# Finish stage: row scaling gathered onto one engine, with an eighth PSUM bank in the rotation and a new order of the statistics pipeline

A Trainium2 kernel in raw Bass, reviewed for correctness before it was run.

## The reference

~~~python
import numpy as np
import jax
import jax.numpy as jnp
def _softmax(x, axis=-1):
    return jax.nn.softmax(x, axis=axis)
def _gelu(x):
    return jax.nn.gelu(x, approximate=True)
def _silu(x):
    return jax.nn.silu(x)
def _sigmoid(x):
    return jax.nn.sigmoid(x)
def _layernorm(x, axis=-1, eps=1e-05):
    m = jnp.mean(x, axis=axis, keepdims=True)
    v = jnp.var(x, axis=axis, keepdims=True)
    return (x - m) / jnp.sqrt(v + eps)
def _scatter_add(tgt, idx, src, axis=0):
    return tgt.at[idx].add(src)
def _segment_sum(src, seg, n):
    return jax.ops.segment_sum(src, seg, n)
kernel_name = 'mk_gnn_resnorm_d2_gnn_r32_c5f608'
def setup_inputs(seed: int=0):
    np.random.seed(seed)
    _w = jnp.asarray
    def _rec_inputs():
        import jax
        import jax.numpy as jnp
        _gk = jax.random.key(seed)
        x = -0.0002117 + 1 * jax.random.normal(jax.random.fold_in(_gk, 1), (10000, 512), jnp.float32)
        src = jax.random.randint(jax.random.fold_in(_gk, 2), (5000,), 0, 10000, jnp.int32)
        dst = jnp.minimum((10000 * jax.random.uniform(jax.random.fold_in(_gk, 3), (5000,)) ** 2.0).astype(jnp.int32), 9999)
        _o = jnp.argsort(dst, stable=True)
        src = src[_o]
        dst = dst[_o]
        edge_attr_512 = -8.16379e-05 + 0.999858 * jax.random.normal(jax.random.fold_in(_gk, 12), (5000, 512), jnp.float32)
        return (x, src, dst, edge_attr_512)
    x, src, dst, edge_attr_512 = _rec_inputs()
    def _L0_gnn_setup():
        import jax, jax.numpy as jnp
        import numpy as np
        N_NODES = 50000
        EMBED_DIM = 512
        N_EDGES = 25000
        NEG_SLOPE = 0.01
        key = jax.random.key(seed)
        k1, k2, k3 = jax.random.split(key, 3)
        X = jax.random.normal(k1, (N_NODES, EMBED_DIM), dtype=jnp.float32)
        W = jax.random.normal(k2, (EMBED_DIM, EMBED_DIM), dtype=jnp.float32) / np.sqrt(EMBED_DIM)
        b = jnp.zeros((EMBED_DIM,), dtype=jnp.float32)
        edge_index = jax.random.randint(k3, (2, N_EDGES), 0, N_NODES, dtype=jnp.int32)
        return {'X': X, 'W': W, 'b': b, 'edge_index': edge_index}
    _L0_gnn_all = _L0_gnn_setup()
    _L0_gnn_in = {k: v for k, v in _L0_gnn_all.items() if k in ('W', 'b')}
    del _L0_gnn_all
    def _L1_gnn_setup():
        import jax, jax.numpy as jnp
        import numpy as np
        N = 50000
        E = 6250
        IN = 512
        H = 8
        D = 64
        EPS = 1e-05
        def _xavier(k, out_f, in_f):
            std = float(np.sqrt(2.0 / (in_f + out_f)))
            return jax.random.normal(k, (out_f, in_f), dtype=jnp.float32) * std
        key = jax.random.key(seed)
        ks = jax.random.split(key, 10)
        z = jnp.zeros((H * D,), jnp.float32)
        return {'node_feat': jax.random.normal(ks[0], (N, IN), dtype=jnp.float32), 'edge_feat': jax.random.normal(ks[1], (E, IN), dtype=jnp.float32), 'src': jax.random.randint(ks[2], (E,), 0, N), 'dst': jax.random.randint(ks[3], (E,), 0, N), 'Wq': _xavier(ks[4], H * D, IN), 'bq': z, 'Wr': _xavier(ks[5], H * D, 3 * IN), 'br': z, 'Wk': _xavier(ks[6], H * D, H * D), 'bk': z, 'Wv': _xavier(ks[7], H * D, H * D), 'bv': z, 'Wo': _xavier(ks[8], H * D, H * D), 'bo': z, 'gamma': jnp.ones((IN,), jnp.float32), 'beta': jnp.zeros((IN,), jnp.float32)}
    _L1_gnn_all = _L1_gnn_setup()
    _L1_gnn_in = {k: v for k, v in _L1_gnn_all.items() if k in ('Wq', 'bq', 'Wr', 'br', 'Wk', 'bk', 'Wv', 'bv', 'Wo', 'bo', 'gamma', 'beta')}
    del _L1_gnn_all
    return {'x': x, 'src': src, 'dst': dst, 'edge_attr_512': edge_attr_512, 'L0_gnn_W': _L0_gnn_in['W'], 'L0_gnn_b': _L0_gnn_in['b'], 'L1_gnn_Wq': _L1_gnn_in['Wq'], 'L1_gnn_bq': _L1_gnn_in['bq'], 'L1_gnn_Wr': _L1_gnn_in['Wr'], 'L1_gnn_br': _L1_gnn_in['br'], 'L1_gnn_Wk': _L1_gnn_in['Wk'], 'L1_gnn_bk': _L1_gnn_in['bk'], 'L1_gnn_Wv': _L1_gnn_in['Wv'], 'L1_gnn_bv': _L1_gnn_in['bv'], 'L1_gnn_Wo': _L1_gnn_in['Wo'], 'L1_gnn_bo': _L1_gnn_in['bo'], 'L1_gnn_gamma': _L1_gnn_in['gamma'], 'L1_gnn_beta': _L1_gnn_in['beta']}
def reference(x, src, dst, edge_attr_512, L0_gnn_W, L0_gnn_b, L1_gnn_Wq, L1_gnn_bq, L1_gnn_Wr, L1_gnn_br, L1_gnn_Wk, L1_gnn_bk, L1_gnn_Wv, L1_gnn_bv, L1_gnn_Wo, L1_gnn_bo, L1_gnn_gamma, L1_gnn_beta):
    import jax
    import jax.numpy as jnp
    def _L0_gnn_ref(X, W, b, edge_index):
        import jax, jax.numpy as jnp
        import numpy as np
        N_NODES = 50000
        EMBED_DIM = 512
        N_EDGES = 25000
        NEG_SLOPE = 0.01
        N = X.shape[0]
        loop = jnp.arange(N, dtype=edge_index.dtype)
        src = jnp.concatenate([edge_index[0], loop])
        dst = jnp.concatenate([edge_index[1], loop])
        deg = jax.ops.segment_sum(jnp.ones_like(dst, dtype=X.dtype), dst, num_segments=N)
        dinv = jnp.where(deg > 0, jax.lax.rsqrt(deg), 0.0)
        norm = dinv[src] * dinv[dst]
        H = X @ W
        msgs = H[src] * norm[:, None]
        out = jax.ops.segment_sum(msgs, dst, num_segments=N) + b
        return jnp.where(out >= 0, out, NEG_SLOPE * out)
    def _L1_gnn_ref(node_feat, edge_feat, src, dst, Wq, bq, Wr, br, Wk, bk, Wv, bv, Wo, bo, gamma, beta):
        import jax, jax.numpy as jnp
        import numpy as np
        N = 50000
        E = 6250
        IN = 512
        H = 8
        D = 64
        EPS = 1e-05
        def _xavier(k, out_f, in_f):
            std = float(np.sqrt(2.0 / (in_f + out_f)))
            return jax.random.normal(k, (out_f, in_f), dtype=jnp.float32) * std
        n = node_feat.shape[0]
        e = edge_feat.shape[0]
        scaler = 1.0 / np.sqrt(D)
        x_cat = jnp.concatenate([node_feat[src], node_feat[dst], edge_feat], axis=-1)
        r = x_cat @ Wr.T + br
        q = (node_feat @ Wq.T + bq).reshape(n, H, D)
        k = (r @ Wk.T + bk).reshape(e, H, D)
        v = (r @ Wv.T + bv).reshape(e, H, D)
        a = jnp.einsum('ehd,ehd->eh', q[dst], k) * scaler
        amax = jax.ops.segment_max(a, dst, num_segments=n)
        ae = jnp.exp(a - amax[dst])
        asum = jax.ops.segment_sum(ae, dst, num_segments=n)
        attn = ae / asum[dst]
        m = v * attn[..., None]
        out = jax.ops.segment_sum(m, dst, num_segments=n).reshape(n, H * D)
        out = out @ Wo.T + bo
        out = node_feat + out
        mean = out.mean(axis=0)
        var = jnp.mean(jnp.square(out - mean), axis=0)
        out = (out - mean) * jax.lax.rsqrt(var + EPS) * gamma + beta
        return out
    edge_index = jnp.stack([src, dst])
    x = _layernorm(x + _L0_gnn_ref(x, L0_gnn_W, L0_gnn_b, edge_index), axis=-1)
    x = _layernorm(x + _L1_gnn_ref(x, edge_attr_512, src, dst, L1_gnn_Wq, L1_gnn_bq, L1_gnn_Wr, L1_gnn_br, L1_gnn_Wk, L1_gnn_bk, L1_gnn_Wv, L1_gnn_bv, L1_gnn_Wo, L1_gnn_bo, L1_gnn_gamma, L1_gnn_beta), axis=-1)
    return x
_drawn_inputs = setup_inputs
def setup_inputs(seed=0):
    import zlib
    import numpy as np
    out = dict(_drawn_inputs(seed))
    spreads = {'L0_gnn_b': (0.0, 0.1),
     'L1_gnn_bq': (0.0, 0.8),
     'L1_gnn_br': (0.0, 0.415),
     'L1_gnn_bk': (0.0, 0.8),
     'L1_gnn_bv': (0.0, 0.412),
     'L1_gnn_bo': (0.0, 0.8),
     'L1_gnn_gamma': (1.0, 0.2),
     'L1_gnn_beta': (0.0, 0.1)}
    factors = {}
    for name, (base, spread) in spreads.items():
        noise = np.random.default_rng([zlib.crc32(name.encode()), seed]).standard_normal(out[name].shape)
        drawn = base * np.exp(spread * noise) if base else spread * noise
        out[name] = jnp.asarray(drawn.astype(out[name].dtype))
    for name, factor in factors.items():
        out[name] = (out[name] * factor).astype(out[name].dtype)
    return out
~~~

## The kernel before

This version passed the check below.

Parts that the change does not touch are left out, as marked.

~~~python
from contextlib import ExitStack
import concourse.bass as bass
from concourse import mybir
F32 = mybir.dt.float32
F32R = mybir.dt.float32r
BF16 = mybir.dt.bfloat16
I32 = mybir.dt.int32
ALU = mybir.AluOpType
ACT = mybir.ActivationFunctionType
AX = mybir.AxisListType
P = 128
N = 10000
E = 5000
D = 512
H = 8
K = D // P
NT = -(-N // P)
NP = NT * P
ET = -(-E // P)
EP = ET * P
BE = 2 * P
NB = EP // BE
LAST = N - (NT - 1) * P
BITS = 7
EPS = 1e-5
NEG_SLOPE = 0.01
START = -1e30
WR_EDGE, W0, WR_SRC, WR_DST, WQ, WK, WV, WO = range(8)
NW = 8
WH = K * D // 2
EARLY = 8
PIECE = 128
HOMES = 12
# ... lines 34 to 61 left out
def gnn_kernel(nc, x, dst_in, src_in, eid_in, ea, weights, br, bv, rows, out):
# ... lines 63 to 65 left out
    def dram(name, shape, dt):
        return nc.dram_tensor(name, shape, dt, kind="Internal").ap()
# ... lines 68 to 77 left out
    with ExitStack() as whole:
        def sem(name, ctx=whole):
            return ctx.enter_context(nc.semaphore(name))
        def sb(ctx, name, shape, dt=F32):
            return ctx.enter_context(nc.sbuf_tensor(name, shape, dt))
        def banks(ctx, name, n=8):
            return [ctx.enter_context(nc.psum_tensor(f"{name}{i}", [P, 512], F32)) for i in range(n)]
# ... lines 85 to 200 left out
def prologue_stage(nc, g):
    sb, sem = g.sb, g.sem
    R = 4
    RP = 4
    PRE = 11
    LATE = 4
    with ExitStack() as ctx:
# ... lines 208 to 228 left out
        WORSE, SUMMED, IN_PSUM, FLAG = 1, 2, 3, 4
# ... lines 230 to 233 left out
        FLOATS, COLUMNS, HOT, HISTOGRAM, CNT, ROOT, DINV = 1, 2, 4, 5, 6, 7, 8
        idx_ok, cum_ok = sem("gather_columns_ready"), sem("prefix_in_psum")
        start_ok, stored, goes_in, dinv_out = sem("start_ready"), sem("pads_stored"), sem("goes_loaded"), sem("dinv_stored")
        ONES, EPSILON, IDENTITY, TABLES, ZERO = 1, 2, 3, 6, 7
# ... lines 238 to 248 left out
        RUNS, ENDS, CARRIED, CARRY_TURNED, COUNTED, TURNED, DEGREES, ROOTS, DINV_DST = 2, 4, 5, 6, 7, 8, 9, 10, 11
# ... lines 250 to 453 left out
    def gpsimd_program(pool):
# ... lines 455 to 467 left out
        nc.gpsimd.iota(ix.iota_row[:], [[1, P]], base=0, channel_multiplier=0, allow_small_or_imprecise_dtypes=True).then_inc(const_ok, 1)
        nc.gpsimd.iota(ix.none_at[:], [[0, NT]], base=EP, channel_multiplier=1, allow_small_or_imprecise_dtypes=True).then_inc(const_ok, 1)
        nc.gpsimd.memset(ix.zero[:], 0.0).then_inc(const_ok, 1)
        pool.wait_ge(flag_step, FLAG)
        flag = pool.value_load(ix.unsorted_i[0:1, 0:1], min_val=0, max_val=EP)
        with pool.If(flag > 0):
            pool.wait_ge(copied, 48)
            nc.gpsimd.dma_start(ix.dst_row[:], g.dst_in[0:EP, :].rearrange("e c -> (e c)").unsqueeze(0).to_broadcast([P, EP])).then_inc(count_in, 16)
            for i, of in enumerate((g.dst_in, g.src_in, g.eid_in)):
                nc.gpsimd.dma_start(ix.cols[:, i, :], of[0:EP, :].rearrange("(t p) c -> p (t c)", p=P), allow_slow_non_contiguous=True).then_inc(count_in, 16)
            nc.gpsimd.iota(ix.place_row[:], [[1, EP]], base=0, channel_multiplier=0, allow_small_or_imprecise_dtypes=True).then_inc(counted, 1)
            pool.wait_ge(rank_ok, 1)
            with pool.Fori(0, ET) as t:
                nc.gpsimd.tensor_copy(ix.put[:, 0:3], ix.cols[:, :, bass.ds(t, 1)].rearrange("p c t -> p (c t)")).then_inc(put_ok, 1)
                nc.gpsimd.tensor_copy(ix.put[:, 3:4], ix.rank[:, bass.ds(t, 1)]).then_inc(put_ok, 1)
                wait_alone(pool, put_ok, 2 * t + 2, g.passed)
                for i, to in enumerate((g.sdst, g.ssrc, g.seid)):
                    nc.gpsimd.indirect_dma_start(out=to, out_offset=bass.IndirectOffsetOnAxis(ap=ix.put[:, 3:4], axis=0), in_=ix.put[:, i:i + 1], in_offset=None).then_inc(put_out, 16)
                pool.wait_ge(put_out, 48 * t + 48)
        nc.gpsimd.engine_nop().then_inc(ordered, 1)
# ... lines 488 to 500 left out
        for t in range(R):
            nc.gpsimd.indirect_dma_start(out=g.node_sum[:, t, :], out_offset=None, in_=g.sum_table,
                                         in_offset=bass.IndirectOffsetOnAxis(ap=g.last_edge[:, t:t + 1], axis=0)).then_inc(g.sum_in[t], 16)
    def tensor_program(pe):
        def turn_tables():
# ... lines 506 to 534 left out
        pe.wait_ge(flag_step, SUMMED)
        pe.matmul(ps_x[0][0:1, 0:1], ix.worse_row[:], g.ones[0:ET, 0:1], start=True, stop=True).then_inc(flag_step, 1)
        edge_part(0)
        edge_part(1)
# ... lines 539 to 546 left out
        for i in range(2):
            pe.transpose(ps_back[1][0:1, i * P:i * P + ET], count[:, i, P - 1:P], g.ident[0:ET, 0:ET]).then_inc(deg_step, 1)
        edge_part(5)
        pe.wait_ge(index_step, CNT)
        pe.matmul(ps_x[0][:, 0:NT], ix.upper[:], ix.cnt[:], start=True, stop=True).then_inc(cum_ok, 1)
        pe.matmul(ps_x[1][:, 0:NT], g.ones[:], ix.cnt[:], start=True, stop=True).then_inc(cum_ok, 1)
        pe.wait_ge(deg_step, CARRIED)
        pe.transpose(ps_back[0][0:ET, 0:1], carried[:, 0:ET], g.ident[0:1, 0:1]).then_inc(deg_step, 1)
        edge_part(6)
        pe.wait_ge(deg_step, COUNTED)
        pe.transpose(ps_back[1][:, 0:ET], count[:, 0, :], g.ident[0:ET, 0:ET]).then_inc(deg_step, 1)
        edge_part(7)
        edge_part(8)
# ... lines 560 to 584 left out
    def vector_program(dve):
# ... lines 586 to 613 left out
        with dve.If(flag > 0):
# ... lines 615 to 618 left out
            with dve.Fori(0, ET) as t:
                v.tensor_scalar(ix.one_row[:], ix.dst_row[:], ix.cols_f[:, 0, bass.ds(t, 1)], 0.0, ALU.is_lt, ALU.add,
                                accum_out=ix.less[:, 0, bass.ds(t, 1)]).then_inc(counted, 1)
                dve.wait_ge(counted, 3 * t + 3)
                v.tensor_scalar(ix.one_row[:], ix.dst_row[:], ix.cols_f[:, 0, bass.ds(t, 1)], None, ALU.is_equal).then_inc(counted, 1)
                dve.wait_ge(counted, 3 * t + 4)
                v.scalar_tensor_tensor(ix.one_row[:], ix.place_row[:], ix.cols_f[:, 2, bass.ds(t, 1)], ix.one_row[:], ALU.is_lt, ALU.mult,
                                       accum_out=ix.less[:, 1, bass.ds(t, 1)]).then_inc(counted, 1)
                dve.wait_ge(counted, 3 * t + 5)
            v.tensor_tensor(ix.rank[:], ix.less[:, 0, :], ix.less[:, 1, :], ALU.add).then_inc(rank_ok, 1)
# ... lines 629 to 693 left out
        dve.wait_ge(deg_step, TURNED)
        v.tensor_scalar(deg[:, 0, :], ps_back[1][:, 0:ET], 1.0, None, ALU.add).then_inc(deg_step, 1)
        low(9)
        dve.wait_ge(deg_step, ROOTS)
# ... lines 698 to 723 left out
def node_stage(nc, g):
    sb, sem = g.sb, g.sem
    with ExitStack() as ctx:
        RX = 8
        RS = 4
        RY = 4
# ... lines 730 to 742 left out
        FIRST_PIECE = 16
        AFTER_PIECES = FIRST_PIECE + (2 * NW - EARLY) * WH // PIECE
# ... lines 745 to 761 left out
    def sync_program(sp):
        def load_later(i):
            g.load_half(sp, g.w_half(g.over_lo, i + EARLY), i + EARLY).then_inc(later_in, 16)
        def step(j, s, on):
# ... lines 766 to 770 left out
            if on(0) and not (isinstance(j, int) and j < RX):
                wait(sp, y_ok, j - RX + 1)
                sp.dma_start(xr[:, s, :], g.x[bass.ds(j * P, P), :]).then_inc(x_in[s], 16)
            if on(10):
                q = (s - 10) % RY
                sp.wait_ge(x1_ok, j - 9)
                sp.dma_start(g.x1_table[bass.ds((j - 10) * P, P), :], x1[:, q, :]).then_inc(x1_out[q], 16)
        sweep(sp, NT, 10, 8, 16, step)
        sp.wait_ge(b_in, 64)
        for s in range(RY):
            sp.wait_ge(x1_out[s], 16 * ((NT - 1 - s) // RY + 1))
    def gpsimd_program(pool):
        for j in range(-2, NT + 6):
# ... lines 784 to 790 left out
            if RS <= t < NT:
                wait(pool, agg_ok, t - RS + 1)
                nc.gpsimd.indirect_dma_start(out=rn[:, t % RS, :], out_offset=None, in_=g.sum_table,
                                             in_offset=bass.IndirectOffsetOnAxis(ap=g.last_edge[:, t:t + 1], axis=0)).then_inc(rn_in[t % RS], 16)
        for acc in (g.acc_x, g.acc_xx, g.sum_y, g.sum_xx):
            nc.gpsimd.memset(acc[:], 0.0)
    def scalar_program(act):
        def step(j, s, on):
            if on(6):
                q = (s - 6) % 2
                if isinstance(j, int) and j == 6:
                    for out in g.part_out:
                        act.wait_ge(out, 16 * ET // len(g.part_out))
                act.wait_ge(mm_ok, j - 5)
                wait(act, y_ok, j - 7)
# ... lines 806 to 815 left out
            if on(9):
                q = (s - 9) % RY
                act.wait_ge(stat_ok, 2 * (j - 9) + 2)
                nc.scalar.activation(root[:, q, :], mv[:, q, 1:2], ACT.Sqrt, bias=g.eps[:]).then_inc(root_ok, 1)
            if on(3):
                if isinstance(j, int) and j == 3:
# ... lines 822 to 825 left out
            if on(10):
                q = (s - 10) % RY
                act.wait_ge(scale_ok, 2 * (j - 10) + 2)
                wait(act, x1_out[q], landed(j, s, 10 + RY, RY))
                nc.scalar.activation(x1[:, q, :], y[:, q, :], ACT.Identity, bias=mv[:, q, 3:4], scale=mv[:, q, 2:3]).then_inc(x1_ok, 1)
        sweep(act, NT, 10, 8, 16, step)
    def vector_program(dve):
# ... lines 833 to 841 left out
        def step(j, s, on):
# ... lines 843 to 852 left out
            if on(8):
                m = (s - 8) % RY
                dve.wait_ge(y_ok, j - 7)
                v.bn_stats(stats[:, m, :], y[:, m, :]).then_inc(stat_ok, 1)
            if on(9):
                m9 = (s - 9) % RY
                dve.wait_ge(root_ok, j - 8)
                v.reciprocal(mv[:, m9, 2:3], root[:, m9, :]).then_inc(scale_ok, 1)
            if on(8):
                wait(dve, x1_ok, j - 8 - RY + 1)
                wait_alone(dve, stat_ok, 2 * (j - 8) + 1, g.passed)
                v.bn_aggr(mv[:, m, 0:2], stats[:, m, :]).then_inc(stat_ok, 1)
            if on(9):
                dve.wait_ge(scale_ok, 2 * (j - 9) + 1)
                v.tensor_scalar(mv[:, m9, 3:4], mv[:, m9, 0:1], mv[:, m9, 2:3], -1.0, ALU.mult, ALU.mult).then_inc(scale_ok, 1)
            if on(2):
                h = s % 2
                dve.wait_ge(x_in[(s - 2) % RX], landed(j, s, 2, RX))
                dve.wait_ge(rn_in[(s - 2) % RS], landed(j, s, 2, RS))
                wait(dve, turned, j - 3)
                v.scalar_tensor_tensor(gr[:, h, :], xr[:, (s - 2) % RX, :], g.dinv_sq[:, bass.ds(j - 2, 1)], rn[:, (s - 2) % RS, :], ALU.mult, ALU.add).then_inc(agg_ok, 1)
            if has_piece(j):
                dve.wait_ge(g.w_hi_ok, j - FIRST_PIECE + EARLY + 1)
                v.tensor_tensor(piece(g.w_lo, j), piece(g.over_lo, j), piece(g.w_hi, j).bitcast(F32), ALU.subtract).then_inc(g.w_lo_ok, 1)
        sweep(dve, NT, 9, 8, 16, step)
    def tensor_program(pe):
        def open_banks():
            pe.wait_ge(g.row_ok, ET)
            pe.wait_ge(g.part_ok, ET)
            for bank in ps_o:
                pe.matmul(bank[:], g.w(g.w_hi, W0, 0, 0, P), g.w(g.w_hi, W0, 0), start=True, stop=True).then_inc(open_ok, 1)
        def step(j, s, on):
            if on(5):
# ... lines 886 to 904 left out
def edge_stage(nc, g):
    sb, sem = g.sb, g.sem
    SN = 4
    with ExitStack() as ctx:
# ... lines 909 to 945 left out
        BIAS_SPLIT, BIAS_KEYS, BIAS_VALUES, BIASES = 2, 3, 4, 7
# ... lines 947 to 964 left out
        MINE = 5
        coef_wide = sem("coef_wide")
        Z = NB - 1
# ... lines 968 to 977 left out
    def sync_program(sp):
        sp.dma_start(bq_row[:], g.rows[1:2, :].to_broadcast([P, D])).then_inc(const_in, 16)
        def step(j, s, on):
            if on(4):
                for q in range(2):
                    sp.wait_ge(u_ok, 2 * (j - 4) + q + 1)
                    sp.dma_start(g.msg_table[bass.ds((j - 4) * BE + q * P, P), :], both[:, q, :]).then_inc(u_out[q], 16)
            if on(0):
                if isinstance(j, int) and j == 0:
                    for q in range(2):
                        sp.wait_ge(rows_in[q], 32)
                wait(sp, gap_ok, j - 1)
                sp.dma_start(goes_b[:, s, :], g.goes_row[0:1, bass.ds(j * BE, BE)].to_broadcast([H, BE])).then_inc(goes_in[s], 16)
            if on(2):
                wait(sp, scan_ok, K * (j - 2))
# ... lines 993 to 1000 left out
            if on(1):
                wait(sp, sq_added, SN * (j - 1))
                for q in range(SN):
                    i = (j - 1) * SN + q
                    if isinstance(i, int) and i >= NT:
                        continue
                    sp.dma_start(node[:, q, :], g.x1_table[bass.ds(i * P, P), :]).then_inc(node_in, 16)
        sweep(sp, NB, 4, 2, 6, step, tail=False)
        def store_u(b):
            for q in range(2):
                sp.wait_ge(u_ok, 2 * b + q + 1)
                sp.dma_start(g.msg_table[b * BE + q * P:b * BE + (q + 1) * P, :], late_u[max(b - Z + 2, 0)][:, q, :]).then_inc(u_out[q], 16)
        store_u(Z - 3)
        sp.wait_ge(r_mm, 2 * NB)
# ... lines 1015 to 1035 left out
    def gpsimd_program(pool):
        def gather(j, s, q):
# ... lines 1038 to 1043 left out
            if not first:
                nc.gpsimd.tensor_copy(idx[:, q, :], g.edge_idx[:, bass.ds(t, 1), 0:3].rearrange("p t c -> p (t c)")).then_inc(idx_ok, 1)
                wait_alone(pool, idx_ok, t - 3, g.passed)
            for o in range(2):
                at = g.edge_idx[:, t, 1 + o:2 + o] if first else idx[:, q, 1 + o:2 + o]
                nc.gpsimd.indirect_dma_start(out=rows[:, q, o, :], out_offset=None, in_=g.x1_table,
                                             in_offset=bass.IndirectOffsetOnAxis(ap=at, axis=0)).then_inc(rows_in[q], 16)
        def gather_part(j, s, q):
            first = isinstance(j, int) and j < 2
            if q == 0 and not first:
                wait_alone(pool, r_turned, 2 * (j - 1), g.passed)
            at = g.edge_idx[:, 2 * j + q, 0:1] if first else idx[:, q, 0:1]
            nc.gpsimd.indirect_dma_start(out=part[:, s, q, :], out_offset=None, in_=g.edge_part,
                                         in_offset=bass.IndirectOffsetOnAxis(ap=at, axis=0)).then_inc(part_in[s], 16)
        for r, out in enumerate(g.x1_out):
            pool.wait_ge(out, 16 * ((NT - 1 - r) // len(g.x1_out) + 1))
        for q in range(2):
            gather(0, 0, q)
# ... lines 1062 to 1068 left out
        def step(j, s, on):
# ... lines 1070 to 1089 left out
            if on(3):
                for q in range(2):
                    t = 2 * (j - 3) + q
                    wait(pool, xx_added, t - 1)
                    nc.gpsimd.tensor_copy(idx2[:, q, :], g.edge_idx[:, bass.ds(t, 1), 2]).then_inc(again_idx, 1)
                    wait_alone(pool, again_idx, t + 1, g.passed)
                    nc.gpsimd.indirect_dma_start(out=again[:, q, :], out_offset=None, in_=g.x1_table,
                                                 in_offset=bass.IndirectOffsetOnAxis(ap=idx2[:, q, :], axis=0)).then_inc(again_in[q], 16)
        sweep(pool, NB, 4, 2, 6, step, tail=False)
        def add_nodes(b):
# ... lines 1100 to 1121 left out
        for i in range(3):
            for q in range(2):
# ... lines 1124 to 1128 left out
                nc.gpsimd.indirect_dma_start(out=late[i][:, q, :], out_offset=None, in_=g.x1_table,
                                             in_offset=bass.IndirectOffsetOnAxis(ap=g.edge_idx[:, t, 2:3], axis=0)).then_inc(late_in[i][0][q], 16)
        pool.wait_ge(r_turned, 2 * (NB - 1))
        nc.gpsimd.affine_select(out=pick, in_=g.ones[0:H, :].unsqueeze(1).to_broadcast([H, K, P]), compare_op=ALU.is_ge, fill=0.0, base=0,
# ... lines 1133 to 1141 left out
    def scalar_program(act):
        def high(j, o):
            if not (isinstance(j, int) and j == 0):
                act.wait_ge(r_mm, 2 * j) if o == 0 else act.wait_ge(q_mm, 2 * j)
            for q in range(2):
                act.wait_ge(turned, 4 * j + 2 * o + q + 1)
# ... lines 1148 to 1152 left out
        def step(j, s, on):
# ... lines 1154 to 1167 left out
            if on(2):
                act.wait_ge(gap_ok, j - 1)
                nc.scalar.activation(expo[:], expo[:], ACT.Exp, scale=float(D // H) ** -0.5).then_inc(exp_ok, 1)
                for q in range(SN):
                    i = (j - 2) * SN + q
# ... lines 1173 to 1190 left out
        def exponents(b):
            act.wait_ge(gap_ok, b + 1)
            nc.scalar.activation(expo[:], expo[:], ACT.Exp, scale=float(D // H) ** -0.5).then_inc(exp_ok, 1)
        def node_squares(b):
            for i in range(SN * b, nodes_up_to(b)):
# ... lines 1196 to 1220 left out
    def vector_program(dve):
# ... lines 1222 to 1298 left out
        def step(j, s, on):
# ... lines 1300 to 1302 left out
            if on(4):
                for q in range(2):
# ... lines 1305 to 1309 left out
                    wait(dve, uu_ok, t - 1)
                    v.scalar_tensor_tensor(both[:, q, :], ps_o[q][:], last, again[:, q, :], ALU.mult, ALU.add).then_inc(u_ok, 1)
                    wait(dve, m_added, t)
                    v.scalar_tensor_tensor(g.sum_y[:], ps_o[q][:], last, g.sum_y[:], ALU.mult, ALU.add).then_inc(m_added, 1)
# ... lines 1314 to 1351 left out
        def add_rows(b, q, o, rows_of, rows_sem, rows_count, to):
# ... lines 1353 to 1357 left out
            else:
                dve.wait_ge(u_out[q], 16 * b)
                dve.wait_ge(uu_ok, t - 1)
            v.scalar_tensor_tensor(to[:, q, :], o[q][:], g.is_last[:, t:t + 1], rows_of[:, q, :], ALU.mult, ALU.add).then_inc(u_ok, 1)
        def add_messages(b, q, o):
            t = 2 * b + q
# ... lines 1364 to 1437 left out
    def tensor_program(pe):
# ... lines 1439 to 1543 left out
        for q in range(2):
            messages(Z - 2, q)
        pe.wait_ge(init_ok, 5)
        pe.wait_ge(cp_ok, NB)
        for m in range(K):
            if m == 2:
                pe.wait_ge(v_ok, K * NB)
            pe.matmul(wide[m][:], pick[:, m, :], expo[:].rearrange("h c e -> h (c e)"), start=True, stop=True).then_inc(coef_wide, 1)
        pe.wait_ge(s_lo, Z)
        pe.wait_ge(k_ok, 2 * NB)
        for q in range(2):
            by_rows(late_o[1][q][:], lambda k: [h[:, k, q * P:(q + 1) * P] for h in st], WO).then_inc(o_mm, 1)
        pe.wait_ge(uu_added, 2 * (Z - 1))
        for k in range(K):
            pe.wait_ge(s_lo, Z + k + 1)
            for q in range(2):
                mm = g.product(pe, late_o[2][q][:], [h[:, k, q * P:(q + 1) * P] for h in rt], [g.w(h, WO, k) for h in (g.w_hi, g.w_lo)], k == 0, k == K - 1)
                if k == K - 1:
                    mm.then_inc(o_mm, 1)
    return sync_program, scalar_program, gpsimd_program, tensor_program, vector_program
def finish_stage(nc, g):
    sb, sem = g.sb, g.sem
    R = 12
    RY = 8
    RM = 8
    AHEAD = 10
    PAIR, NORM = 12, 15
    STATS, PAIRED = 2, 4
    LATE = 4
    with ExitStack() as ctx:
        more = sb(ctx, "fin_x1_more", [P, HOMES - 8, K * D])
        consts = sb(ctx, "fin_consts", [P, 3, K])
        mean = sb(ctx, "fin_mean", [P, K])
        var = sb(ctx, "fin_var", [P, K])
        factor = sb(ctx, "fin_factor", [P, 2, K])
        hi = sb(ctx, "fin_factor_hi", [P, 2, K], F32R)
        lo = sb(ctx, "fin_factor_lo", [P, 2, K])
        lo_turned = sb(ctx, "fin_shift_lo_turned", [P, K])
        mirror = sb(ctx, "fin_mirror", [P, P])
        scale_hi = sb(ctx, "fin_scale_hi", [P, K, P], F32R)
        scale_lo = sb(ctx, "fin_scale_lo", [P, K, P], F32R)
        shift_hi = sb(ctx, "fin_shift_hi", [P, K, P])
        shift = sb(ctx, "fin_shift", [P, K, P], F32R)
        ones_r = sb(ctx, "fin_ones", [P, P], F32R)
        scale_row = sb(ctx, "fin_scale_row", [P, D])
        stats = sb(ctx, "fin_stats", [P, RM, 6])
        mv = sb(ctx, "fin_mv", [P, RM, 2])
        root = sb(ctx, "fin_root", [P, RM, 1])
        rstd = sb(ctx, "fin_rstd", [P, RM, 1])
        bias = sb(ctx, "fin_bias", [P, RM, 1])
        u_more = sb(ctx, "fin_u_more", [P, K * D])
        ps = g.ps
        g.x1_homes = g.x1_homes + [more[:, i, :] for i in range(HOMES - 8)]
        scale = ps[1]
        sum_banks = ps[3:8] + [ps[0], ps[2]]
        def quarter(slot, j):
            return slot[:, j % 4 * D:(j % 4 + 1) * D]
        def x1(j):
            return quarter(g.x1_homes[j // 4 % HOMES], j)
        def u(j):
            return quarter((g.over_lo[:, WK, :], g.over_lo[:, WV, :], u_more)[j // 4 % 3], j)
        def y(j):
            return quarter((g.over_lo, g.over_hi)[j // 4 % 2][:, WO, :], j)
        def bank(j):
            return sum_banks[j % 7][:]
        def by_pool(j):
            return j % 4 == 2
        def scaled_by_pool(j):
            return sum(by_pool(i) for i in range(j + 1))
        def scaled_in_psum(j):
            return j + 1 - scaled_by_pool(j)
        const_in = g.const_in
        sums_ok = g.sums_ok
        u_ok, tot_ok, var_ok, std_ok, mirrored = (sem(n) for n in (
            "fin_x_copied", "fin_totals", "fin_var_ok", "fin_std", "fin_mirrored"))
        split_ok, rows_ok, wide_ok, shift_ok = (sem(n) for n in (
            "fin_factors_split", "fin_rows_spread", "fin_scale_spread", "fin_shift_ok"))
        u_in = g.sum_in + g.x_in[2:4] + g.part_in + g.x_in[0:2] + g.again_in
        x_in = g.node_in + g.x1_out
        x_before = [landed(NT - 1 - s, 0, 0, 8) for s in range(8)] + [landed(NT - 1 - s, 0, 0, 4) for s in range(4)]
        u_before = [landed(NT - 1 - s, 0, 0, 4) for s in range(4)] + [32 * ET // 4] * 2 + [32 * NB // 2] * 2 + [32 * ET // 4 + 16] * 2 + [16 * (NB - 2)] * 2
        us_ok, pool_ok, sum_ok, stat_ok, root_ok, scale_ok, norm_ok = (sem(n) for n in (
            "fin_u_scaled_in_psum", "fin_u_scaled_by_pool", "fin_y_summed", "fin_stat", "fin_root_ok", "fin_scale_ok", "fin_norm"))
        open_ok = g.open_ok
        BANKS = 4 + len(sum_banks)
        SCALE_IN_PSUM, SCALE_ROW = 1, 2
        y_out = g.w_in[1:5] + g.row_out[0:2] + g.u_out
        y_before = [32] * 3 + [16] + [16 * ET // 4] * 2 + [16 * NB] * 2
        mine = g.step_v
    def sync_program(sp):
        sp.wait_ge(g.coef_scanned, K * (NB - 1))
        for i in range(3):
            sp.dma_start(consts[:, i, :], g.rows[3 + i:4 + i, :].rearrange("a (k p) -> p (a k)", p=P), allow_slow_non_contiguous=True).then_inc(const_in, 16)
        sp.wait_ge(g.k_mm, 2 * NB)
        sp.wait_ge(g.v_mm, NB)
        for i in range(6, 8):
            load_x1(nc, g, i)
        sp.wait_ge(g.o_mm, 2 * NB)
        sp.wait_ge(g.uu_ok, 2 * NB)
        sp.wait_ge(g.uu_added, 2 * NB)
        sp.wait_ge(g.xx_added, 2 * NB)
        for i in range(8, HOMES):
            load_x1(nc, g, i)
        for j in range(NT):
            i = HOMES + j // 8
            if j % 8 == 0 and 4 * i < NT:
                sp.wait_ge(sum_ok, 4 * (i - HOMES) + 4)
                load_x1(nc, g, i)
            r = LAST if j == NT - 1 else P
            sp.wait_ge(norm_ok, j + 1)
            sp.dma_start(g.out[j * P:j * P + r, :], y(j)[0:r, :]).then_inc(y_out[j % RY], 16)
        sp.wait_ge(const_in, 128)
        for s in range(RY):
            sp.wait_ge(y_out[s], y_before[s] + 16 * ((NT - 1 - s) // RY + 1))
    def gpsimd_program(pool):
        pool.wait_ge(g.coef_scanned, K * (NB - 1))
        nc.gpsimd.affine_select(out=mirror[:], in_=g.ones[:], compare_op=ALU.is_equal, fill=0.0, base=1 - P, pattern=[[1, P]], channel_multiplier=1).then_inc(mirrored, 1)
        for out in g.u_out:
            pool.wait_ge(out, 16 * NB)
        for k in range(NT + LATE):
            if k < NT:
                pool.wait_ge(u_ok, k + 1)
                nc.gpsimd.indirect_dma_start(out=u(k), out_offset=None, in_=g.msg_table,
                                             in_offset=bass.IndirectOffsetOnAxis(ap=g.last_edge[:, k:k + 1], axis=0),
                                             bounds_check=EP - 1, oob_is_err=False).then_inc(u_in[k % R], 16)
            j = k - LATE
            if j >= 0 and by_pool(j):
                pool.wait_ge(wide_ok, SCALE_ROW)
                pool.wait_ge(u_in[j % R], u_before[j % R] + 16 * (j // R + 1))
                nc.gpsimd.tensor_tensor(u(j), u(j), scale_row[:], ALU.mult).then_inc(pool_ok, 1)
    def tensor_program(pe):
        def write_whole(to):
            pe.matmul(to[:], g.w(g.w_hi, WO, 0, 0, P), g.w(g.w_hi, WO, 0), start=True, stop=True).then_inc(open_ok, 1)
        pe.wait_ge(g.coef_scanned, K * NB)
        for i, acc in enumerate((g.sum_y, g.acc_xx)):
            pe.wait_ge(sums_ok, i + 1)
            for k in range(K):
                mm = pe.matmul(ps[0][:, i * K + k:i * K + k + 1], acc[:, k * P:(k + 1) * P], g.ones[:, 0:1], start=True, stop=True)
        mm.then_inc(tot_ok, 1)
        pe.wait_ge(g.uu_added, 2 * NB)
        for whole in sum_banks[0:5]:
            write_whole(whole)
        pe.wait_ge(split_ok, 3)
        pe.wait_ge(rows_ok, K)
        pe.matmul(scale[:], ones_r[:], scale_hi[:].rearrange("p k n -> p (k n)"), start=True, stop=False)
        pe.matmul(scale[:], ones_r[:], scale_lo[:].rearrange("p k n -> p (k n)"), start=False, stop=True).then_inc(wide_ok, 1)
        pe.wait_ge(mirrored, 1)
        pe.wait_ge(split_ok, 5)
        pe.matmul(ps[2][:, 0:K], mirror[:], lo[:, 1, :], start=True, stop=True).then_inc(mirrored, 1)
        pe.wait_ge(split_ok, 6)
        for whole in sum_banks[5:7]:
            write_whole(whole)
        pe.wait_ge(shift_ok, K)
        for j in range(NT):
            if by_pool(j):
                wait(pe, norm_ok, j - 6)
                pe.wait_ge(u_ok, j + 1)
                pe.matmul(bank(j), ones_r[:], shift[:].rearrange("p k n -> p (k n)"), start=True, stop=False)
                pe.matmul(bank(j), g.ident[:], x1(j), start=False, stop=False)
                pe.wait_ge(pool_ok, scaled_by_pool(j))
                pe.matmul(bank(j), g.ident[:], u(j), start=False, stop=True).then_inc(sum_ok, 1)
            else:
                pe.wait_ge(u_ok, j + 1)
                pe.wait_ge(us_ok, scaled_in_psum(j))
                pe.matmul(bank(j), ones_r[:], shift[:].rearrange("p k n -> p (k n)"), start=False, stop=False, skip_group_check=True)
                pe.matmul(bank(j), g.ident[:], x1(j), start=False, stop=True, skip_group_check=True).then_inc(sum_ok, 1)
    def scalar_program(act):
        def copy(j):
            i = j // 4
            act.wait_ge(x_in[i % HOMES], x_before[i % HOMES] + 16 * (i // HOMES + 1))
            wait(act, sum_ok, j - R + 1)
            nc.scalar.copy(u(j), x1(j)).then_inc(u_ok, 1)
        act.wait_ge(g.k_mm, 2 * NB)
        act.wait_ge(g.v_mm, NB)
        for j in range(AHEAD):
            copy(j)
        act.wait_ge(var_ok, 1)
        nc.scalar.activation(var[:], var[:], ACT.Sqrt, bias=g.eps[:]).then_inc(std_ok, 1)
        act.wait_ge(split_ok, 2)
        for k in range(K):
            nc.scalar.activation(scale_lo[:, k, :], g.ident[:], ACT.Copy, scale=lo[:, 0, k:k + 1]).then_inc(rows_ok, 1)
        act.wait_ge(split_ok, 4)
        for k in range(K):
            nc.scalar.activation(shift_hi[:, k, :], g.ident[:], ACT.Copy, scale=hi[:, 1, k:k + 1].bitcast(F32)).then_inc(rows_ok, 1)
        act.wait_ge(wide_ok, SCALE_IN_PSUM)
        nc.scalar.copy(scale_row[:], scale[:]).then_inc(wide_ok, 1)
        for k in range(AHEAD, NT + NORM):
            if k < NT:
                copy(k)
            j = k - PAIR
            if 0 <= j < NT and (j % 2 == 1 or j == NT - 1):
                m = j // 2 * 2 % RM
                act.wait_ge(stat_ok, 2 * j + 2)
                n = j % 2 + 1
                nc.scalar.activation(root[:, m:m + n, :], mv[:, m:m + n, 1:2], ACT.Sqrt, bias=g.eps[:]).then_inc(root_ok, 1)
            j = k - NORM
            if j >= 0:
                act.wait_ge(scale_ok, 2 * (j // 2) + 2)
                wait(act, y_out[j % RY], y_before[j % RY] + 16 * (j // RY))
                nc.scalar.activation(y(j), bank(j), ACT.Identity, bias=bias[:, j % RM, :], scale=rstd[:, j % RM, :]).then_inc(norm_ok, 1)
    def vector_program(dve):
        v = nc.vector
# ... lines 1746 to 1757 left out
        then(v.tensor_tensor(var[:], mean[:], mean[:], ALU.mult))
        then(v.scalar_tensor_tensor(var[:], ps[0][:, K:2 * K], 1.0 / N, var[:], ALU.mult, ALU.subtract))
        v.tensor_scalar(var[:], var[:], 0.0, None, ALU.max).then_inc(var_ok, 1)
        then(v.tensor_tensor(mean[:], mean[:], consts[:, 0, :], ALU.add))
        then(v.tensor_tensor(mean[:], consts[:, 0, :], mean[:], ALU.subtract))
        dve.wait_ge(std_ok, 1)
        then(v.reciprocal(var[:], var[:]))
        then(v.tensor_tensor(factor[:, 0, :], var[:], consts[:, 1, :], ALU.mult))
        v.tensor_copy(hi[:, 0, :], factor[:, 0, :]).then_inc(split_ok, 1)
        dve.wait_ge(split_ok, 1)
        v.tensor_tensor(lo[:, 0, :], factor[:, 0, :], hi[:, 0, :].bitcast(F32), ALU.subtract).then_inc(split_ok, 1)
        v.tensor_tensor(scale_hi[:], g.ident[:].unsqueeze(1).to_broadcast([P, K, P]),
                        hi[:, 0, :].bitcast(F32).unsqueeze(2).to_broadcast([P, K, P]), ALU.mult).then_inc(split_ok, 1)
        then(v.tensor_tensor(mean[:], mean[:], factor[:, 0, :], ALU.mult))
        then(v.tensor_tensor(factor[:, 1, :], mean[:], consts[:, 2, :], ALU.add))
        v.tensor_copy(hi[:, 1, :], factor[:, 1, :]).then_inc(split_ok, 1)
        dve.wait_ge(split_ok, 4)
        v.tensor_tensor(lo[:, 1, :], factor[:, 1, :], hi[:, 1, :].bitcast(F32), ALU.subtract).then_inc(split_ok, 1)
        dve.wait_ge(mirrored, 2)
        v.tensor_copy(lo_turned[:], ps[2][:, 0:K]).then_inc(split_ok, 1)
        dve.wait_ge(split_ok, 6)
        for k in range(K):
            dve.wait_ge(rows_ok, K + k + 1)
            v.scalar_tensor_tensor(shift[:, k, :], mirror[:], lo_turned[:, k:k + 1], shift_hi[:, k, :], ALU.mult, ALU.add).then_inc(shift_ok, 1)
        dve.wait_ge(wide_ok, SCALE_ROW)
        dve.wait_ge(open_ok, BANKS)
        for k in range(NT + PAIRED + 1):
            j = k
            if j < NT and not by_pool(j):
                dve.wait_ge(u_in[j % R], u_before[j % R] + 16 * (j // R + 1))
                wait(dve, norm_ok, j - 6)
                v.tensor_tensor(bank(j), u(j), scale[:], ALU.mult).then_inc(us_ok, 1)
            done = k - PAIRED
            pair = 0 <= done < NT and (done % 2 == 1 or done == NT - 1)
            m, n = done // 2 * 2 % RM, done % 2 + 1
            if pair:
                dve.wait_ge(root_ok, done // 2 + 1)
                v.reciprocal(rstd[:, m:m + n, :], root[:, m:m + n, :]).then_inc(scale_ok, 1)
            j = k - STATS
            if 0 <= j < NT:
                dve.wait_ge(sum_ok, j + 1)
                v.bn_stats(stats[:, j % RM, :], bank(j)).then_inc(stat_ok, 1)
            if pair:
                dve.wait_ge(scale_ok, done // 2 * 2 + 1)
                v.scalar_tensor_tensor(bias[:, m:m + n, :], mv[:, m:m + n, 0:1], -1.0, rstd[:, m:m + n, :], ALU.mult, ALU.mult).then_inc(scale_ok, 1)
            if 0 <= j < NT:
                wait(dve, norm_ok, j - RM + 1)
                wait_alone(dve, stat_ok, 2 * j + 1, g.passed)
                v.bn_aggr(mv[:, j % RM, :], stats[:, j % RM, :]).then_inc(stat_ok, 1)
    return sync_program, scalar_program, gpsimd_program, tensor_program, vector_program
_OUTS = [((N, D), "float32")]
def kernel(**inputs):
    import numpy as np
    import concourse.bacc as bacc
    from concourse.bass_utils import run_bass_kernel_spmd
    a = {k: np.asarray(v) for k, v in inputs.items()}
    def padded(rows, n, fill=0):
        to = np.full((n,) + rows.shape[1:], fill, rows.dtype)
        to[:rows.shape[0]] = rows
        return to
    wr = a["L1_gnn_Wr"].T
    arrays = {
        "x": padded(a["x"], NP),
        "dst_in": padded(a["dst"].reshape(E, 1), EP + P, N),
        "src_in": padded(a["src"].reshape(E, 1), EP + P),
        "eid_in": np.arange(EP + P, dtype=np.int32).reshape(EP + P, 1),
        "ea": padded(a["edge_attr_512"], EP).reshape(ET, P, K, P).transpose(0, 3, 2, 1).reshape(EP, D),
        "weights": np.concatenate([wr[2 * D:], a["L0_gnn_W"], wr[:D], wr[D:2 * D], a["L1_gnn_Wq"].T,
                                   a["L1_gnn_Wk"].T, a["L1_gnn_Wv"].T, a["L1_gnn_Wo"].T]),
        "br": a["L1_gnn_br"],
        "bv": a["L1_gnn_bv"],
        "rows": np.stack([a[n] for n in ("L0_gnn_b", "L1_gnn_bq", "L1_gnn_bk", "L1_gnn_bo", "L1_gnn_gamma", "L1_gnn_beta")]),
    }
    arrays = {f"in_{k}": np.ascontiguousarray(v) for k, v in arrays.items()}
    nc = bacc.Bacc("TRN2", target_bir_lowering=False, num_devices=1)
    args = [nc.dram_tensor(k, v.shape, mybir.dt.from_np(v.dtype), kind="ExternalInput").ap() for k, v in arrays.items()]
    out = nc.dram_tensor("out_0_dram", (N, D), F32, kind="ExternalOutput").ap()
# ... lines 1835 to 1838 left out
~~~

## The change

The finish stage used to split the multiplication of `u` by the scale row: GPSIMD took every fourth tile and VectorE did the rest into PSUM. The change gives all tiles to VectorE, which now reads the SBUF copy `scale_row`. The PSUM bank that held the scale is therefore free to join `sum_banks` as an eighth bank. GPSIMD is left with the gathers alone, TensorE has one path for every tile, and the statistics run one trip later (`STATS, PAIRED = 3, 5`), so VectorE waits less on TensorE and ScalarE.

~~~diff
--- before.py
+++ after.py
@@ -1567,10 +1567,9 @@
     RY = 8
     RM = 8
     AHEAD = 10
     PAIR, NORM = 12, 15
-    STATS, PAIRED = 2, 4
-    LATE = 4
+    STATS, PAIRED = 3, 5
     with ExitStack() as ctx:
         more = sb(ctx, "fin_x1_more", [P, HOMES - 8, K * D])
         consts = sb(ctx, "fin_consts", [P, 3, K])
         mean = sb(ctx, "fin_mean", [P, K])
@@ -1594,9 +1593,9 @@
         u_more = sb(ctx, "fin_u_more", [P, K * D])
         ps = g.ps
         g.x1_homes = g.x1_homes + [more[:, i, :] for i in range(HOMES - 8)]
         scale = ps[1]
-        sum_banks = ps[3:8] + [ps[0], ps[2]]
+        sum_banks = ps[3:8] + [ps[0], ps[2], scale]
         def quarter(slot, j):
             return slot[:, j % 4 * D:(j % 4 + 1) * D]
         def x1(j):
             return quarter(g.x1_homes[j // 4 % HOMES], j)
@@ -1604,15 +1603,9 @@
             return quarter((g.over_lo[:, WK, :], g.over_lo[:, WV, :], u_more)[j // 4 % 3], j)
         def y(j):
             return quarter((g.over_lo, g.over_hi)[j // 4 % 2][:, WO, :], j)
         def bank(j):
-            return sum_banks[j % 7][:]
-        def by_pool(j):
-            return j % 4 == 2
-        def scaled_by_pool(j):
-            return sum(by_pool(i) for i in range(j + 1))
-        def scaled_in_psum(j):
-            return j + 1 - scaled_by_pool(j)
+            return sum_banks[j % len(sum_banks)][:]
         const_in = g.const_in
         sums_ok = g.sums_ok
         u_ok, tot_ok, var_ok, std_ok, mirrored = (sem(n) for n in (
             "fin_x_copied", "fin_totals", "fin_var_ok", "fin_std", "fin_mirrored"))
@@ -1621,10 +1614,10 @@
         u_in = g.sum_in + g.x_in[2:4] + g.part_in + g.x_in[0:2] + g.again_in
         x_in = g.node_in + g.x1_out
         x_before = [landed(NT - 1 - s, 0, 0, 8) for s in range(8)] + [landed(NT - 1 - s, 0, 0, 4) for s in range(4)]
         u_before = [landed(NT - 1 - s, 0, 0, 4) for s in range(4)] + [32 * ET // 4] * 2 + [32 * NB // 2] * 2 + [32 * ET // 4 + 16] * 2 + [16 * (NB - 2)] * 2
-        us_ok, pool_ok, sum_ok, stat_ok, root_ok, scale_ok, norm_ok = (sem(n) for n in (
-            "fin_u_scaled_in_psum", "fin_u_scaled_by_pool", "fin_y_summed", "fin_stat", "fin_root_ok", "fin_scale_ok", "fin_norm"))
+        us_ok, sum_ok, stat_ok, root_ok, scale_ok, norm_ok = (sem(n) for n in (
+            "fin_u_scaled_in_psum", "fin_y_summed", "fin_stat", "fin_root_ok", "fin_scale_ok", "fin_norm"))
         open_ok = g.open_ok
         BANKS = 4 + len(sum_banks)
         SCALE_IN_PSUM, SCALE_ROW = 1, 2
         y_out = g.w_in[1:5] + g.row_out[0:2] + g.u_out
@@ -1659,19 +1652,13 @@
         pool.wait_ge(g.coef_scanned, K * (NB - 1))
         nc.gpsimd.affine_select(out=mirror[:], in_=g.ones[:], compare_op=ALU.is_equal, fill=0.0, base=1 - P, pattern=[[1, P]], channel_multiplier=1).then_inc(mirrored, 1)
         for out in g.u_out:
             pool.wait_ge(out, 16 * NB)
-        for k in range(NT + LATE):
-            if k < NT:
-                pool.wait_ge(u_ok, k + 1)
-                nc.gpsimd.indirect_dma_start(out=u(k), out_offset=None, in_=g.msg_table,
-                                             in_offset=bass.IndirectOffsetOnAxis(ap=g.last_edge[:, k:k + 1], axis=0),
-                                             bounds_check=EP - 1, oob_is_err=False).then_inc(u_in[k % R], 16)
-            j = k - LATE
-            if j >= 0 and by_pool(j):
-                pool.wait_ge(wide_ok, SCALE_ROW)
-                pool.wait_ge(u_in[j % R], u_before[j % R] + 16 * (j // R + 1))
-                nc.gpsimd.tensor_tensor(u(j), u(j), scale_row[:], ALU.mult).then_inc(pool_ok, 1)
+        for k in range(NT):
+            pool.wait_ge(u_ok, k + 1)
+            nc.gpsimd.indirect_dma_start(out=u(k), out_offset=None, in_=g.msg_table,
+                                         in_offset=bass.IndirectOffsetOnAxis(ap=g.last_edge[:, k:k + 1], axis=0),
+                                         bounds_check=EP - 1, oob_is_err=False).then_inc(u_in[k % R], 16)
     def tensor_program(pe):
         def write_whole(to):
             pe.matmul(to[:], g.w(g.w_hi, WO, 0, 0, P), g.w(g.w_hi, WO, 0), start=True, stop=True).then_inc(open_ok, 1)
         pe.wait_ge(g.coef_scanned, K * NB)
@@ -1692,22 +1679,16 @@
         pe.matmul(ps[2][:, 0:K], mirror[:], lo[:, 1, :], start=True, stop=True).then_inc(mirrored, 1)
         pe.wait_ge(split_ok, 6)
         for whole in sum_banks[5:7]:
             write_whole(whole)
+        pe.wait_ge(wide_ok, SCALE_ROW)
+        write_whole(scale)
         pe.wait_ge(shift_ok, K)
         for j in range(NT):
-            if by_pool(j):
-                wait(pe, norm_ok, j - 6)
-                pe.wait_ge(u_ok, j + 1)
-                pe.matmul(bank(j), ones_r[:], shift[:].rearrange("p k n -> p (k n)"), start=True, stop=False)
-                pe.matmul(bank(j), g.ident[:], x1(j), start=False, stop=False)
-                pe.wait_ge(pool_ok, scaled_by_pool(j))
-                pe.matmul(bank(j), g.ident[:], u(j), start=False, stop=True).then_inc(sum_ok, 1)
-            else:
-                pe.wait_ge(u_ok, j + 1)
-                pe.wait_ge(us_ok, scaled_in_psum(j))
-                pe.matmul(bank(j), ones_r[:], shift[:].rearrange("p k n -> p (k n)"), start=False, stop=False, skip_group_check=True)
-                pe.matmul(bank(j), g.ident[:], x1(j), start=False, stop=True, skip_group_check=True).then_inc(sum_ok, 1)
+            pe.wait_ge(u_ok, j + 1)
+            pe.wait_ge(us_ok, j + 1)
+            pe.matmul(bank(j), ones_r[:], shift[:].rearrange("p k n -> p (k n)"), start=False, stop=False, skip_group_check=True)
+            pe.matmul(bank(j), g.ident[:], x1(j), start=False, stop=True, skip_group_check=True).then_inc(sum_ok, 1)
     def scalar_program(act):
         def copy(j):
             i = j // 4
             act.wait_ge(x_in[i % HOMES], x_before[i % HOMES] + 16 * (i // HOMES + 1))
@@ -1781,30 +1762,28 @@
             v.scalar_tensor_tensor(shift[:, k, :], mirror[:], lo_turned[:, k:k + 1], shift_hi[:, k, :], ALU.mult, ALU.add).then_inc(shift_ok, 1)
         dve.wait_ge(wide_ok, SCALE_ROW)
         dve.wait_ge(open_ok, BANKS)
         for k in range(NT + PAIRED + 1):
-            j = k
-            if j < NT and not by_pool(j):
-                dve.wait_ge(u_in[j % R], u_before[j % R] + 16 * (j // R + 1))
-                wait(dve, norm_ok, j - 6)
-                v.tensor_tensor(bank(j), u(j), scale[:], ALU.mult).then_inc(us_ok, 1)
-            done = k - PAIRED
+            stat, done = k - STATS, k - PAIRED
             pair = 0 <= done < NT and (done % 2 == 1 or done == NT - 1)
             m, n = done // 2 * 2 % RM, done % 2 + 1
+            if 0 <= stat < NT:
+                dve.wait_ge(sum_ok, stat + 1)
+                v.bn_stats(stats[:, stat % RM, :], bank(stat)).then_inc(stat_ok, 1)
             if pair:
                 dve.wait_ge(root_ok, done // 2 + 1)
                 v.reciprocal(rstd[:, m:m + n, :], root[:, m:m + n, :]).then_inc(scale_ok, 1)
-            j = k - STATS
-            if 0 <= j < NT:
-                dve.wait_ge(sum_ok, j + 1)
-                v.bn_stats(stats[:, j % RM, :], bank(j)).then_inc(stat_ok, 1)
+            if k < NT:
+                dve.wait_ge(u_in[k % R], u_before[k % R] + 16 * (k // R + 1))
+                wait(dve, norm_ok, k - len(sum_banks) + 1)
+                v.tensor_tensor(bank(k), u(k), scale_row[:], ALU.mult).then_inc(us_ok, 1)
             if pair:
                 dve.wait_ge(scale_ok, done // 2 * 2 + 1)
                 v.scalar_tensor_tensor(bias[:, m:m + n, :], mv[:, m:m + n, 0:1], -1.0, rstd[:, m:m + n, :], ALU.mult, ALU.mult).then_inc(scale_ok, 1)
-            if 0 <= j < NT:
-                wait(dve, norm_ok, j - RM + 1)
-                wait_alone(dve, stat_ok, 2 * j + 1, g.passed)
-                v.bn_aggr(mv[:, j % RM, :], stats[:, j % RM, :]).then_inc(stat_ok, 1)
+            if 0 <= stat < NT:
+                wait(dve, norm_ok, stat - RM + 1)
+                wait_alone(dve, stat_ok, 2 * stat + 1, g.passed)
+                v.bn_aggr(mv[:, stat % RM, :], stats[:, stat % RM, :]).then_inc(stat_ok, 1)
     return sync_program, scalar_program, gpsimd_program, tensor_program, vector_program
 _OUTS = [((N, D), "float32")]
 def kernel(**inputs):
     import numpy as np
~~~

## The check

The check is the build for the chip, then a run in the instruction-level simulator with its race detector on. The run must end, and the outputs must be finite and agree with the reference within bounds. The ways it can end:

A. it passes
B. a data race: two accesses to the same memory (SBUF, PSUM or DRAM) that nothing orders, a PSUM bank conflict among them
C. a semaphore race: a wait that different increments can meet, or an increment or clear that is not ordered with a wait and can change what the wait sees
D. deadlock or hang: instructions wait on each other for ever, whether the build finds the cycle, the simulator stops, or the run times out
E. NaN or inf turns up in an output or on the way
F. wrong values: finite, but they differ from the reference by more than the check allows
G. a read of memory that was never written or still holds another tile's data, or an access out of bounds
H. the build refuses the kernel: no space, an operand or instruction that the hardware rules do not allow, or a check of the builder such as low-precision accumulation
I. the chip stops the program with an error

## The review, before the run

NT is 79, R is 12, RM is 8, and there are now 8 banks.

**Bank `ps[1]`, the highest risk.** TensorE writes the scale there and raises `wide_ok` to 1. ScalarE copies it to `scale_row` and raises it to 2. TensorE then runs `pe.wait_ge(wide_ok, SCALE_ROW)` before `write_whole(scale)`, so the overwrite follows the only remaining reader. VectorE now multiplies by `scale_row[:]`, behind its own wait for `SCALE_ROW`, and no longer reads `scale`.

**Written bits.** No matmul in the loop has `start=True` any more. The Trainium skill's PSUM page says that a VectorE write leaves the bits alone and that a matmul without the first flag adds where the bit is set. Each bank therefore needs one whole write beforehand. The slices `[0:5]` and `[5:7]` plus `scale` cover all eight banks. `BANKS = 4 + len(sum_banks)` is 12, which matches 4 node-stage increments plus 5 + 2 + 1. The old loop already ran two tiles in a row on one bank without a start (j = 0 and 7).

**`write_whole` operand.** It reads `w_hi` at WO, and `y` uses `over_hi[:, WO, :]`, which may be the same bytes. The first such write is norm(4). That follows the VectorE wait for `open_ok` 12, hence the last whole write.

**Reuse of `bank(k)`.** `wait(dve, norm_ok, k - len(sum_banks) + 1)` is `norm_ok >= k-7`, so norm(k-8) has read the bank. That norm follows `scale_ok`, and so bn_stats(k-8). TensorE waits `us_ok >= j+1`, with one increment per tile in order. Dropping its `norm_ok` wait is safe because `us_ok` carries it.

**`u`, `x1` and the gathers.** Copy(j) waits for sum(j-12), which follows the VectorE read of that slot. VectorE now takes every `u_in` wait, including the residues 2, 6 and 10 that GPSIMD used to take, with the same `u_before`. Gather k+12 is issued after copy(k+12), so two gathers never share a semaphore in flight. Gathers 7 to 9 can now start before `wide_ok` reaches 2. They still follow their copies and the complete `u_out` counts. The TensorE `u_ok` wait that protects `x1` is kept.

**Small rings.**
- `rstd` and `bias`: the write at trip k has done = k-5 and needs norm(k-13), or `norm_ok >= k-12`. The previous trip's product waited for k-8. At the tail, done = 78 needs 71, and product 78 waited for 71.
- `mv`: bn_aggr waits `norm_ok >= stat-7`.
- `stats`: the previous aggregate of that slot completed long before, through the `stat_ok` chain.
- `stat_ok` rises strictly as bn_stats, bn_aggr, so `2 * stat + 1` is exact.
- `scale_ok` ends at 80 for 40 pairs, and the last norm waits for 80.

**Deadlock, the place that deserves the least trust.** At trip k, the reciprocal needs the root that ScalarE issues at trip k+7. That trip first needs sum(k-5), and the root needs bn_aggr(k-5) from VectorE trip k-2. ScalarE's preceding norm(k-9) needs a pair finished at trip k-4. The product needs norm(k-8), also at ScalarE trip k+7. Its pair is finished at VectorE trip k-2 for even k or k-3 for odd k. Everything points backwards. For example, product 8 needs norm(0) at ScalarE trip 15, which needs root(3) and so bn_aggr(3) at VectorE trip 6. The x1 loads also precede their copies: load 19 needs norms through 55, and ScalarE has issued norm 60 before copy(76). In the setup, ScalarE reaches `scale_row` without needing the new whole write, so no cycle forms there.

**Trip counts.** `range(85)` covers stat 78 at k = 81 and done = 78 at k = 83.

**Names, operands, numerics.** The deleted helpers have no visible user left. Both product inputs start at partition 0, and the output is fp32 in PSUM. `scale_row` is an fp32 copy of the same values, so only the rounding of the former GPSIMD tiles can move.

Chances: A 0.91, B 0.02, C 0.01, D 0.02, E 0.005, F 0.015, G 0.005, H 0.01, I 0.005.

Forecast: A

## The result

The version passed the check. It also gave the right result on a Trainium2 chip.

## Which parts matter

Each of these was run through the same check:

- the change without its part at lines 1796 to 1806 (from `j = k - STATS`) of the kernel before: deadlocked ("DeadlockException: Deadlock detected! / simulate(): machine quiescent with 14 timeline(s) still parked — deadlock: /   core 0 I-11251: parked on SemWait { wait: SyncWait { sync_type: semaphore, id: 250, ant_name: Some("fin_y_summed"), wait_mode: sem_ge_imm, wait_value: Some(1), wait_reg: None }, receive_overhead_ns: 7 }")

## Why

The risk sits in the eighth bank, the moved multiplication and the new order of VectorE's loop.

**The bank that held the scale.** `ps[1]` is now used by three engines in turn. TensorE forms the scale and raises `wide_ok` to 1. ScalarE copies it with `nc.scalar.copy(scale_row[:], scale[:]).then_inc(wide_ok, 1)`. TensorE overwrites it only after `pe.wait_ge(wide_ok, SCALE_ROW)`. The product reads `scale_row[:]`, behind VectorE's own wait for `SCALE_ROW`, so no later reader of the scale remains in PSUM. Without the TensorE wait, nothing visible would order `write_whole(scale)` after ScalarE's read (not run).

**The count of whole writes.** VectorE waits `dve.wait_ge(open_ok, BANKS)`, with `BANKS = 4 + len(sum_banks)`, which is 12. The finish stage supplies 5 + 2 + 1, and the four earlier increments are consistent with the version before, where the sum was 11. Adding the bank to the list without adding `write_whole(scale)` would leave VectorE waiting for a twelfth increment (not run).

**Accumulating on a VectorE write.** The Trainium skill's PSUM page says that VectorE writes leave the written bits alone, and that a matmul without the first flag adds where the bit is set. Every bank has had a matmul with `start=True` over its whole width, and no matmul in the loop clears bits. So each of the two matmuls of a tile adds to the product that VectorE wrote.

**Reuse of a bank.** Tile k uses the bank of tile k-8. Before the product, `wait(dve, norm_ok, k - len(sum_banks) + 1)` asks for k-7 norms, which includes norm(k-8). TensorE no longer waits on `norm_ok`, but `pe.wait_ge(us_ok, j + 1)` carries that order. One count less in VectorE's wait would let the product overwrite a bank that ScalarE may still read (not run).

**Reuse of `u`.** Every tile now has its `u_in` wait on VectorE. Copy(j+12) waits for the sum of tile j, and that sum follows product j through `us_ok`. Gathers that share a semaphore are thereby kept apart.

**No cycle.** In trip k, bn_stats(k-3) comes before product k in code order. It needs the sum of tile k-3, whose product VectorE issued three trips earlier. Product k needs norm(k-8), which ScalarE issues at its trip k+7. Of VectorE's work, that trip needs at most the product and the aggregate of tile k-5 and the scale and bias of the pair that holds tile k-8, all issued by trip k-2. With `STATS` at 0, bn_stats would wait in front of its own tile's product and the loop would stop (not run).

**The run with a part left out.** Without the replacement of the old lines from `j = k - STATS`, the loop has no product, so nothing raises `us_ok`. TensorE's tile 0 stands at `pe.wait_ge(us_ok, j + 1)`, ahead of the matmul that raises `sum_ok`. The reported wait is for `fin_y_summed` at 1. Two engines ask for that value: VectorE at its first bn_stats, and ScalarE at copy(12) through `wait(act, sum_ok, j - R + 1)`. The message does not say which it is, but both depend on that same TensorE matmul.

That run shows that taking the product out of its old place must come together with putting it in at the new one. It does not test the distance of 8, the `SCALE_ROW` wait or the choice of 3 and 5. Those rest on the code and on the passing runs. The bodies of `wait` and `wait_alone` are not shown.

## On a chip

A simulator pass leaves open whether the engines' real timing and the real PSUM bits agree with the model: the PSUM page says that two engines on one bank and quadrant at once raise an error, and that one group's clearing of another's bits gives wrong numbers with no error. Here the chip run gave the right result, so that is settled for this run; whether the change is faster is not shown.

## The review in hindsight

The forecast was right. The step that decided it was the trip arithmetic for the place it trusted least: product k needs norm(k-8) at ScalarE trip k+7, whose inputs VectorE finished by trip k-2, so "Everything points backwards". The account of the scale bank, with `pe.wait_ge(wide_ok, SCALE_ROW)` and the total of 12 for `BANKS`, closed the other main suspicion.

One count is stricter than the bits require: after "Each bank therefore needs one whole write beforehand", which holds, the review counts `write_whole(scale)` as the thing that sets the bits in `ps[1]`. The scale's own matmul into `scale[:]` with `start=True` had already covered the whole bank. What visibly depends on the extra write is the count of `open_ok`. The conclusion is unaffected.

## What to carry to other kernels

When work moves from two engines to one, check the increments and the waits of the progress semaphore together: in the run with a part left out, the new wait on `us_ok` had no increment behind it and the kernel deadlocked. When a PSUM bank that held a constant joins a rotation, check that its last reader is waited for before the overwrite. Check also that the bank's written bits are set before matmuls accumulate onto data that VectorE wrote, because on the PSUM page those writes do not set them.
